# A change to a kernel

A Trainium2 kernel in raw Bass. Each change is traced through the code before it is run; then its result is given, and at the end why.

## The inputs

The reference program's inputs, by name, type and shape:

~~~text
x: float32 [2500, 512]
src: int32 [40000]
dst: int32 [40000]
edge_type_10: int32 [40000]
edge_weight: float32 [40000]
L0_gnn_Wq: float32 [2, 512, 512]
L0_gnn_bq: float32 [2, 512]
L0_gnn_Wk: float32 [2, 512, 512]
L0_gnn_bk: float32 [2, 512]
L0_gnn_Wv: float32 [2, 512, 512]
L0_gnn_bv: float32 [2, 512]
L0_gnn_Ws: float32 [2, 512, 512]
L0_gnn_bs: float32 [2, 512]
L0_gnn_W1: float32 [512, 1024]
L0_gnn_b1: float32 [1024]
L0_gnn_W2: float32 [1024, 512]
L0_gnn_b2: float32 [512]
L0_gnn_ln_g: float32 [512]
L0_gnn_ln_b: float32 [512]
~~~

## The kernel

This version passes the check below. Parts that the changes do not touch are left out, as marked.

~~~python
import concourse.bass as bass
from concourse import mybir
from contextlib import ExitStack
F32 = mybir.dt.float32
F32R = mybir.dt.float32r
U8 = mybir.dt.uint8
BF16 = mybir.dt.bfloat16
I32 = mybir.dt.int32
ALU = mybir.AluOpType
ACT = mybir.ActivationFunctionType
AX = mybir.AxisListType
P = 128
NODES, EDGES, C, HEADS, LAYERS = 2500, 40000, 512, 8, 2
HID = 2 * C
D = C // HEADS
KC = C // P
# ... lines 17 to 23 left out
FINE = FINE_ROWS + BLOCKS - 1
FINE_GROUPS = -(-FINE // P)
FINE_TABLE = FINE_GROUPS * P
# ... lines 27 to 51 left out
BIASES = 4
KEY_BIAS = slice(96, 98)
# ... lines 54 to 70 left out
class Phase:
    def __init__(self, nc, stack, tag):
        self.nc, self.stack, self.tag, self.sems = nc, stack, tag, []
    def sb(self, name, shape, dt=F32):
        return self.stack.enter_context(self.nc.sbuf_tensor(f"{self.tag}_{name}", shape, dt))
    def ps(self, name, shape):
        return self.stack.enter_context(self.nc.psum_tensor(f"{self.tag}_{name}", shape, F32))
# ... lines 78 to 122 left out
def first_keys(nc, k):
    with ExitStack() as stack:
# ... lines 125 to 128 left out
        rows_raw, rows_lo = ph.sb("rows_raw", [P, C]), ph.sb("rows_lo", [P, C], F32R)
# ... lines 130 to 132 left out
        raw = ph.sb("raw", [P, 2, KC, C])
        flat_xt = lambda b, part: xt[:, b % XS, part].rearrange("p c n -> p (c n)")
        matrices = (k.Wk, k.Wq, k.Wv, k.Ws)
        split_at = (w_k, k.wq, k.w_v, k.w_skip)
        bias_rows = (k.bq, k.bv, k.bs)
        half = lambda i: slice(i * KC // 2, (i + 1) * KC // 2)
# ... lines 139 to 149 left out
        before, sizes_before = ph.sb("before", [P, BLOCKS, BLOCKS]), ph.sb("sizes_before", [P, 2, BLOCKS, BLOCKS])
        number, at_entry = ph.sb("number", [P, FINE_GROUPS]), ph.sb("at_entry", [P, FINE_GROUPS])
        mixed_i = ph.sb("mixed_i", [P, 2, FINE_GROUPS], I32)
        mixed, skipped, lone = ph.sb("mixed", [P, 2, FINE_GROUPS]), ph.sb("skipped", [P, FINE_GROUPS]), ph.sb("lone", [P, FINE_GROUPS])
        WHAT, OWNERS = (4, 3), (2 * BLOCKS, BLOCKS)
        begun, active = ([ph.sb(f"{name}{u}", [P, FINE_GROUPS, n]) for u, n in enumerate(OWNERS)] for name in ("begun", "active"))
        of_block = [ph.sb(f"of_block{u}", [P, n, OWNERS[u]]) for u, n in enumerate(WHAT)]
        picked = [ph.sb(f"picked{u}", [P, FINE_GROUPS, n, OWNERS[u]]) for u, n in enumerate(WHAT)]
        of_entry = [ph.sb(f"of_entry{u}", [P, FINE_GROUPS, n]) for u, n in enumerate(WHAT)]
        block_lo, row_no, row_i = ([ph.sb(f"{name}{u}", [P, FINE_GROUPS], t) for u in range(2)]
                                   for name, t in (("block_lo", F32), ("row_no", F32), ("row_i", I32)))
        src_i, sdst_i = ph.sb("src_i", [P, FINE_GROUPS, P], I32), ph.sb("sdst_i", [P, FINE_GROUPS, P], I32)
        src_f, sdst_f, local, inside = (ph.sb(n, [P, FINE_GROUPS, P]) for n in ("src_f", "sdst_f", "local", "inside"))
        local8 = ph.sb("local8", [P, FINE_GROUPS, P], U8)
# ... lines 164 to 167 left out
        fine_src_i, fine_dst_i = fine(0).bitcast(I32), fine(1).bitcast(I32)
        fine_src, fine_dst, fine_local, key = fine(2), fine(3), fine(4), fine(5)
# ... lines 170 to 174 left out
        marks = raw[:].rearrange("p u c n -> p (u c n)").bitcast(BF16)
# ... lines 176 to 189 left out
        k_hi, k_lo, w_hi, w_lo = (ph.sem(n) for n in ("k_hi", "k_lo", "w_hi", "w_lo"))
        bias_in, rows_in, rows_hi, rows_split, rows_put = (ph.sem(n) for n in ("bias_in", "rows_in", "rows_hi", "rows_split", "rows_put"))
# ... lines 192 to 196 left out
        rows_known, fine_in, edges_in, fine_cast, edges_cast = (
            ph.sem(n) for n in ("rows_known", "fine_in", "edges_in", "fine_cast", "edges_cast"))
# ... lines 199 to 209 left out
        def pair(which, g):
            n = 4 + which * FINE_GROUPS + g
# ... lines 212 to 214 left out
        mixed_ps = small[0:1, 2 * FINE_TABLE // TPS:2 * FINE_TABLE // TPS + 2 * FINE_GROUPS * MIXED_GROUP
                         ].rearrange("p (i n) -> p i n", i=2)
        def listed(g, n):
            return slice(g * P, min((g + 1) * P, n))
        with nc.Block(no_gpsimd_drain=True) as block:
            @block.sync
            def _(sp):
                w_rows = lambda i: matrices[i][0].rearrange("(c p) n -> p c n", p=P)
                sp.dma_start(dst_i[:], k.dst.rearrange("(p c) -> p c", p=P)).then_inc(dst_in, 16)
                for i in range(2):
                    sp.dma_start(raw[:, 0, half(i)], w_rows(0)[:, half(i)]).then_inc(k_raw_in[i], 16)
                sp.dma_start(raw[:, 1], w_rows(1)).then_inc(raw_in[1], 16)
                sp.dma_start(bias_k[:], k.bk[0].partition_broadcast(P)).then_inc(bias_in, 16)
                for i, b in enumerate(bias_rows):
                    sp.dma_start(rows_raw[32 * i:32 * i + 1, :], b[0:1, :]).then_inc(rows_in, 16)
                for b in range(BLOCKS):
                    if b == 2:
                        sp.wait_ge(k_lo, 2)
                        sp.dma_start(raw[:, 0], w_rows(2)).then_inc(raw_in[2], 16)
                    if b == 16:
                        sp.wait_ge(rows_split, 1)
                        for i in range(len(bias_rows)):
                            sp.dma_start(k.bias[32 * i + 1:32 * i + 2, :].bitcast(F32), rows_lo[32 * i:32 * i + 1, :].bitcast(F32)
                                         ).then_inc(rows_put, 16)
                    if b == 4:
                        sp.wait_ge(w_lo, 1)
                        sp.dma_start(raw[:, 1], w_rows(3)).then_inc(raw_in[3], 16)
                    sp.wait_ge(lo_ready, b + 1)
                    sp.dma_start(k.xt_d[b * P:(b + 1) * P, :], xt[:, b % XS].rearrange("p a c n -> p (a c n)").bitcast(F32)
                                 ).then_inc(xt_stored[b % XS], 16)
                    sp.wait_ge(out_done, b + 1)
                    sp.dma_start(k.k_d[b * P:(b + 1) * P, :], k_out[:, b % KS, :]).then_inc(k_stored[b % KS], 16)
                    if b == TABLES_AT:
                        sp.wait_ge(local_known, 1)
                        for g in range(FINE_GROUPS):
                            sp.dma_start(k.local_d[g * P * P:(g + 1) * P * P].rearrange("(p e) -> p e", p=P),
                                         local8[:, g, :]).then_inc(local_out, 16)
                    if b == BLOCKS - 2:
                        sp.wait_ge(fresh_known, 1)
                        sp.dma_start(k.fresh_d, fresh).then_inc(k.marks_out, 16)
                        sp.wait_ge(others_known, 1)
                        sp.dma_start(k.others_d[0], of_first).then_inc(k.marks_out, 16)
                sp.wait_ge(others_known, 2)
                sp.dma_start(k.others_d[1], of_last).then_inc(k.marks_out, 16)
                for u in range(XS):
                    sp.wait_ge(xt_stored[u], 16 * (BLOCKS // XS))
                for u in range(KS):
                    sp.wait_ge(k_stored[u], 16 * (BLOCKS // KS))
                sp.wait_ge(rows_put, 16 * len(bias_rows))
                sp.wait_ge(local_out, 16 * FINE_GROUPS)
            @block.gpsimd
            def _(pool):
                pool.wait_ge(w_hi, 1)
                nc.gpsimd.tensor_tensor(k.wq[1][:], raw[:, 1], k.wq[0][:].bitcast(F32), ALU.subtract).then_inc(w_lo, 1)
                nc.gpsimd.memset(k.edge[:], 0.0).then_inc(edge_cleared, 1)
                pool.wait_ge(rows_known, 1)
                for g in range(FINE_GROUPS):
                    at = bass.IndirectOffsetOnAxis(ap=row_i[1][:, g:g + 1], axis=0)
                    nc.gpsimd.indirect_dma_start(fine_src_i[:, g, :], None,
# ... lines 274 to 279 stand in the diff
                    nc.gpsimd.indirect_dma_start(src_i[:, g, :], None,
# ... lines 281 to 289 stand in the diff
                pool.wait_ge(edge_cleared, 1)
            @block.tensor
            def _(pe):
                def turn(b):
                    u, at = b % 2, b % XS
                    pe.wait_ge(x_in[at], 16 * (b // XS + 1))
                    if b >= 2:
                        pe.wait_ge(lo_ready, b - 1)
                    for c in range(KC):
                        last = nc.tensor.transpose(xt_ps[u][:, c * P:(c + 1) * P], x[:, at, c * P:(c + 1) * P], k.ident[:])
                    last.then_inc(turned, 1)
                def turn_tables():
                    pe.wait_ge(fine_cast, 2)
                    pe.wait_ge(keys_known, 1)
                    for g in range(FINE_GROUPS):
                        nc.tensor.matmul(place_ps[:, g * P:(g + 1) * P], of_entry[1][:, g, 0:1], k.ident[:], start=True, stop=True)
                    for which, table in enumerate((fine_src, key)):
                        for g in range(FINE_GROUPS):
                            last = nc.tensor.transpose(fine_pair(which, g), table[:, g, :], k.ident[:])
                    last.then_inc(tables_turned, 1)
                def turn_steps():
                    pe.wait_ge(edges_cast, 2)
                    pe.wait_ge(own_known, 1)
                    pe.wait_ge(keys_copied, QUARTS)
                    for i in range(2):
                        for g in range(FINE_GROUPS):
                            n, m = P // TPS, MIXED_GROUP
                            nc.tensor.matmul(rows_ps[:, i, g * n:(g + 1) * n], of_entry[0][:, g, i:i + 1],
                                             k.ident[:, 0:P:TPS], start=True, stop=True)
                            nc.tensor.matmul(mixed_ps[:, i, g * m:(g + 1) * m], of_entry[0][:, g, i:i + 1],
                                             k.ident[:, 1:P:TPS * BODY], start=True, stop=True)
                    for which, table in enumerate((src_f, local)):
                        for g in range(FINE_GROUPS):
                            last = nc.tensor.transpose(pair(which, g), table[:, g, :], k.ident[:])
                    last.then_inc(steps_turned, 1)
                def turn_keys(n):
                    if n == 0:
                        pe.wait_ge(keys_ready, 1)
                        pe.wait_ge(src_taken, 1)
                    if n >= 2:
                        pe.wait_ge(keys_copied, n - 1)
                    for g in range(n * QUART, min((n + 1) * QUART, CT)):
                        last = nc.tensor.transpose(key_ps[:, n % 2, (g % QUART) * P:(g % QUART + 1) * P],
                                                   key8_all[:, g * P:(g + 1) * P], k.ident[:])
# ... lines 334 to 369 left out
            def _(act):
# ... lines 371 to 378 left out
                def weight_high(i):
                    act.wait_ge(raw_in[i], 16)
                    nc.scalar.activation(split_at[i][0][:], raw[:, i % 2], ACT.Copy).then_inc(w_hi, 1)
                def copy_keys(n):
                    at = slice(n * QUART * P, min((n + 1) * QUART, CT) * P)
                    act.wait_ge(keys_turned, n + 1)
                    nc.scalar.copy(key_s[:, at], key_ps[:, n % 2, 0:at.stop - at.start]).then_inc(keys_copied, 1)
                def take_sources():
                    act.wait_ge(tables_turned, 1)
                    for g in range(FINE_GROUPS):
# ... lines 389 to 394 left out
                def take_step_sources():
                    act.wait_ge(steps_turned, 1)
                    for g in range(FINE_GROUPS):
                        at = listed(g, SCORED)
                        nc.scalar.copy(k.step_src[:, at], pair(0, g)[:, 0:at.stop - at.start])
                for b in range(XS):
                    load_x(b)
                high_part(0)
                for i in range(2):
                    act.wait_ge(k_raw_in[i], 16)
                    nc.scalar.activation(w_k[0][:, half(i)], raw[:, 0, half(i)], ACT.Copy).then_inc(k_hi, 1)
                high_part(1)
                weight_high(1)
                act.wait_ge(rows_in, 16 * len(bias_rows))
                for i in range(len(bias_rows)):
                    at = slice(32 * i, 32 * i + 1)
                    last = nc.scalar.activation(k.bias[at, :], rows_raw[at, :], ACT.Copy)
                last.then_inc(rows_hi, 1)
                for b in range(2, BLOCKS):
                    high_part(b)
                    if b == 2:
                        for ready in (0, 1):
                            load_x(ready + XS)
                    if b + XS < BLOCKS:
                        load_x(b + XS)
                    if b in (6, 8):
                        weight_high(b // 2 - 1)
                    if b == TABLES_AT + 2:
                        take_sources()
                    if b == TABLES_AT + 3:
                        spread_keys()
                    if b == STEPS_AT + 1:
                        take_step_sources()
                    for n in keys_at(b - 1):
                        copy_keys(n)
            @block.vector
            def _(dve):
                v = nc.vector
                link = chain(dve, steps)
                numbers = k.iota_row[:, 0:BLOCKS]
                def low_part(b):
                    dve.wait_ge(hi_ready, b + 1)
                    v.tensor_tensor(flat_xt(b, 1), xt_ps[b % 2][:], flat_xt(b, 0).bitcast(F32), ALU.subtract).then_inc(lo_ready, 1)
                def take_keys(b):
                    u = b % KS
                    if b == 0:
                        dve.wait_ge(bias_in, 16)
                    if b >= KS:
                        dve.wait_ge(k_stored[u], 16 * (b // KS))
                    dve.wait_ge(product, b + 1)
                    v.tensor_tensor(k_out[:, u, :], out_ps[b % 2][:], bias_k[:], ALU.add).then_inc(out_done, 1)
                def low_rows():
                    dve.wait_ge(rows_hi, 1)
                    for i in range(len(bias_rows)):
                        at = slice(32 * i, 32 * i + 1)
                        last = v.tensor_tensor(rows_lo[at, :], rows_raw[at, :], k.bias[at, :].bitcast(F32), ALU.subtract)
                    last.then_inc(rows_split, 1)
                def count_below(first, stop):
                    for b in range(first, stop):
                        last = v.tensor_scalar(below[:, b, :], dst_f[:], float(b * P), 0.0, ALU.is_lt, ALU.add,
                                               accum_out=count[:, b:b + 1])
                    return last
                SHIFT = P.bit_length() - 1
                def sizes():
                    dve.wait_ge(summed, 1)
                    link(v.tensor_copy(start[:], small[:, 0:BLOCKS + 1]))
                    v.tensor_copy(start_i[:], start[:])
                    v.tensor_tensor(passed[:], start[:, 1:], start[:, 0:BLOCKS], ALU.is_gt)
                    link(v.tensor_scalar(stop[:], start[:, 1:], float((1 << SHIFT) - 1), None, ALU.add))
                    link(v.tensor_scalar(rows_i[:], start_i[:, 0:BLOCKS], SHIFT, None, ALU.logical_shift_right))
                    link(v.tensor_copy(first[:], rows_i[:]))
                    link(v.tensor_copy(rows_i[:], stop[:]))
                    link(v.tensor_scalar(rows_i[:], rows_i[:], SHIFT, None, ALU.logical_shift_right))
                    link(v.tensor_copy(stop[:], rows_i[:]))
                    link(v.tensor_tensor(size[:], stop[:], first[:], ALU.subtract))
                    link(v.tensor_tensor(size[:], size[:], passed[:], ALU.mult))
                square = lambda a, axis: a.unsqueeze(axis).to_broadcast([P, BLOCKS, BLOCKS])
                def ranks():
                    v.tensor_copy(rows_i[:], size[:])
                    link(v.scalar_tensor_tensor(rank[:], size[:], float(P), numbers, ALU.mult, ALU.subtract))
                    link(v.tensor_tensor(before[:], square(rank[:], 1), square(rank[:], 2), ALU.is_gt))
                    v.tensor_reduce(place[:], before[:], AX.X, ALU.add)
                def begins_of_blocks():
                    link(v.tensor_tensor(sizes_before[:, 0], before[:], square(size[:], 1), ALU.mult))
                    link(v.tensor_reduce(begins[:], sizes_before[:, 0], AX.X, ALU.add))
                    link(v.tensor_tensor(ends_at[:], begins[:], size[:], ALU.add))
                def active_blocks(u, at, first_at, stop_at):
                    by_group = lambda a: a.unsqueeze(1).to_broadcast([P, FINE_GROUPS, OWNERS[u]])
                    at = at.unsqueeze(2).to_broadcast([P, FINE_GROUPS, OWNERS[u]])
                    v.tensor_tensor(begun[u][:], by_group(first_at), at, ALU.is_le)
                    link(v.tensor_tensor(active[u][:], by_group(stop_at), at, ALU.is_gt))
                    link(v.tensor_tensor(active[u][:], active[u][:], begun[u][:], ALU.mult))
                def pick(u, at):
                    n = WHAT[u]
                    for g in range(FINE_GROUPS):
                        last = v.tensor_tensor(picked[u][:, g], active[u][:, g].unsqueeze(1).to_broadcast([P, n, OWNERS[u]]),
                                               of_block[u][:], ALU.mult)
                    link(last)
                    link(v.tensor_reduce(of_entry[u][:].rearrange("p g i -> p (g i)"),
                                         picked[u][:].rearrange("p g i b -> p (g i) b"), AX.X, ALU.add))
                    link(v.tensor_tensor(row_no[u][:], of_entry[u][:, :, n - 2], at, ALU.add))
                    link(v.tensor_scalar(row_no[u][:], row_no[u][:], float(FINE_ROWS - 1), 0.0, ALU.min, ALU.max))
                    v.tensor_copy(row_i[u][:], row_no[u][:]).then_inc(rows_known, 1)
                    v.tensor_scalar(block_lo[u][:], of_entry[u][:, :, n - 1], float(BLOCKS * P), None, ALU.add).then_inc(lo_known, 1)
                def tiles_of_places():
                    for g in range(FINE_GROUPS):
                        last = v.tensor_scalar(number[:, g:g + 1], k.iota_col[:], float(g * P), None, ALU.add)
                    v.tensor_copy(of_block[1][:, 0, :], place[:])
                    v.tensor_tensor(of_block[1][:, 1, :], first[:], begins[:], ALU.subtract)
# ... lines 504 to 506 left out
                def lone_tiles():
# ... lines 508 to 512 left out
                    link(v.tensor_tensor(share[:, 0], size[:], share[:, 1], ALU.subtract))
# ... lines 514 to 526 left out
                def entries_of_steps():
                    m = TPS * BODY
                    for u in range(2):
                        last = v.tensor_scalar(mixed[:, u], number[:], float(m - TPS + TPS * u), None, ALU.add)
                    link(last)
                    link(v.tensor_copy(mixed_i[:], mixed[:]))
                    link(v.tensor_scalar(mixed_i[:], mixed_i[:], m.bit_length() - 1, None, ALU.logical_shift_right))
                    link(v.tensor_copy(mixed[:], mixed_i[:]))
                    v.tensor_scalar(skipped[:], mixed[:, 0], pairs[:, 0:1], float(-TPS), ALU.min, ALU.mult)
                    v.tensor_scalar(lone[:], mixed[:, 0], pairs[:, 0:1], None, ALU.is_lt)
                    link(v.tensor_tensor(mixed[:, 1], mixed[:, 1], mixed[:, 0], ALU.subtract))
                    link(v.tensor_tensor(lone[:], lone[:], mixed[:, 1], ALU.mult))
                    link(v.tensor_scalar(mixed[:, 0], mixed[:, 0], float(TPS - m + TPS), float(-LONE), ALU.mult, ALU.add))
                    link(v.tensor_tensor(lone[:], lone[:], mixed[:, 0], ALU.mult))
                    link(v.scalar_tensor_tensor(at_entry[:], number[:], float(LONE), skipped[:], ALU.add, ALU.add))
                    link(v.tensor_tensor(at_entry[:], at_entry[:], lone[:], ALU.add))
                def rows_of_steps():
                    u_of = lambda n: of_block[0][:, n, :].rearrange("p (u b) -> p u b", u=2)
                    both = lambda a: a.unsqueeze(1).to_broadcast([P, 2, BLOCKS])
                    v.tensor_scalar(u_of(0), both(numbers), order[:, 0:1], None, ALU.subtract)
                    link(v.tensor_tensor(u_of(2), share_first[:], share_begins[:], ALU.subtract))
                    v.tensor_scalar(u_of(3), both(numbers), float(P), float(-BLOCKS * P), ALU.mult, ALU.add)
                    link(v.tensor_tensor(sizes_before[:, 0, 0, :], begins[:], first[:], ALU.subtract))
                    link(v.tensor_tensor(u_of(1), u_of(2), both(sizes_before[:, 0, 0, :]), ALU.add))
                    flat = lambda a: a[:].rearrange("p u b -> p (u b)")
                    active_blocks(0, at_entry[:], flat(share_begins), flat(share_ends))
                    pick(0, at_entry[:])
# ... lines 554 to 561 left out
                    link(v.tensor_reduce(order[:], before[:], AX.X, ALU.add))
                    v.tensor_copy(k.order_row[:], order[0:1, :])
                def own_edges(out, dst, inside, lo, groups):
                    for g in range(groups):
                        last = v.tensor_scalar(out[:, g, :], dst[:, g, :], lo[:, g:g + 1], None, ALU.subtract)
                    link(last)
                    link(v.tensor_scalar(inside, out, 0.0, None, ALU.is_ge))
                    link(v.scalar_tensor_tensor(inside, out, float(P), inside, ALU.is_lt, ALU.mult))
                def only_own(out, of, inside, none):
                    link(v.scalar_tensor_tensor(out, of, float(-none), inside, ALU.add, ALU.mult))
                    return v.tensor_scalar(out, out, float(none), None, ALU.add)
                def own_tiles():
                    dve.wait_ge(fine_cast, 1)
                    dve.wait_ge(lo_known, 1)
                    own_edges(fine_local, fine_dst, inside[:], block_lo[1], FINE_GROUPS)
                def tile_numbers():
                    link(only_own(fine_local, fine_local, inside[:], NONE))
                    v.tensor_copy(local8[:], fine_local).then_inc(local_known, 1)
                    link(only_own(key, fine_dst, inside[:], -1))
                    dve.sem_inc(keys_known, 1)
                def own_steps():
                    dve.wait_ge(edges_cast, 1)
                    dve.wait_ge(lo_known, 2)
                    own_edges(local[:], sdst_f[:], inside[:], block_lo[0], FINE_GROUPS)
                def step_numbers():
                    only_own(local[:], local[:], inside[:], NONE).then_inc(own_known, 1)
                def take_tables():
                    dve.wait_ge(tables_turned, 1)
                    v.tensor_copy(k.place_row[:], place_ps[:, 0:SCORED])
                    for g in range(FINE_GROUPS):
                        last = v.tensor_copy(key_table[:, g * P:(g + 1) * P], fine_pair(1, g))
                    last.then_inc(tables_taken, 1)
                def take_steps():
                    dve.wait_ge(steps_turned, 1)
                    v.tensor_copy(k.block_row[:], rows_ps[:, 0, 0:LISTED])
                    v.tensor_copy(k.score_row[:], rows_ps[:, 1, 0:LISTED])
                    v.tensor_copy(k.mixed_block[:], mixed_ps[:, 0, 0:MIXED])
                    v.tensor_copy(k.mixed_score[:], mixed_ps[:, 1, 0:MIXED])
                    for g in range(FINE_GROUPS):
                        at = listed(g, SCORED)
                        v.tensor_copy(k.local_t[:, at], pair(1, g)[:, 0:at.stop - at.start])
                def mark_starts():
                    dve.wait_ge(keys_copied, QUARTS)
                    v.memset(starts[:, 0:1], 0.0)
# ... lines 606 to 611 stand in the diff
                def mark_first():
                    v.tensor_scalar(of_first, key_s, ends[:, 0:1], -BIG, ALU.not_equal, ALU.mult).then_inc(others_known, 1)
                def mark_last():
                    v.tensor_scalar(of_last, key_s, ends[:, 1:2], -BIG, ALU.not_equal, ALU.mult).then_inc(others_known, 1)
                def link_chunks():
                    dve.wait_ge(ends_turned, 1)
                    v.tensor_copy(row_first[:], key_ps[0:1, 0, 0:P].rearrange("p (c h) -> p h c", h=HEADS))
                    for t in (goes_on, k.link_f, k.link_b, k.seed_b):
                        v.memset(t[:], 0.0)
                    link(v.tensor_copy(row_last[:], key_ps[0:1, 0, P:2 * P].rearrange("p (c h) -> p h c", h=HEADS)))
                    v.tensor_tensor(whole_chunk[:], row_first[:], row_last[:], ALU.is_equal)
                    link(v.tensor_tensor(goes_on[:, :, 1:], row_first[:, :, 1:], row_last[:, :, 0:CHUNKS - 1], ALU.is_equal))
                    a, b = slice(1, CHUNKS), slice(0, CHUNKS - 1)
                    v.tensor_tensor(k.link_f[:, :, a], goes_on[:, :, a], whole_chunk[:, :, b], ALU.mult)
                    v.tensor_tensor(k.link_b[:, :, b], goes_on[:, :, a], whole_chunk[:, :, a], ALU.mult)
                    v.tensor_copy(k.seed_b[:, :, b], goes_on[:, :, a])
# ... lines 628 to 636 stand in the diff
                    elif b == 3:
                        ranks()
                        begins_of_blocks()
                    elif b == 4:
# ... lines 641 to 666 stand in the diff
                        mark_first()
                    elif b == 17:
                        mark_last()
                        take_steps()
                    elif b == 18:
                        link_chunks()
                dve.wait_ge(dst_in, 16)
                link(v.tensor_copy(dst_f[:], dst_i[:]))
                count_below(0, 6)
                low_part(0)
                for i in range(2):
                    dve.wait_ge(k_hi, i + 1)
                    v.tensor_tensor(w_k[1][:, half(i)], raw[:, 0, half(i)], w_k[0][:, half(i)].bitcast(F32),
                                    ALU.subtract).then_inc(k_lo, 1)
                low_part(1)
                count_below(6, BLOCKS + 1).then_inc(counted, 1)
                for b in range(BLOCKS):
                    if 1 <= b < BLOCKS - 1:
                        low_part(b + 1)
                    take_keys(b)
                    between(b)
        ph.give_back()
def side_product(nc, out, xt, w, bias, ones, c, n):
    if c == KC:
        return nc.tensor.matmul(out, ones, bias, start=False, stop=True)
    a, b = ((0, 0), (0, 1), (1, 0))[n]
    return nc.tensor.matmul(out, xt[:, a, c, :], w[b][:, c, :], start=c == 0 and n == 0, stop=False)
def gather_rows(nc, k, pool, table, rows, sources, index, held, first_index, wait_index, asked, arrived, rows_used, used, steps,
                begun=0, unrolled=0):
    n = HALF * TPS
    turns = index.shape[1]
    halves = steps // HALF
    nc.gpsimd.tensor_copy(index[:, 0:held, :], sources[:, 0:held * n].rearrange("p (h n) -> p h n", n=n)).then_inc(first_index, 1)
    pool.wait_ge(first_index, 1)
    def gather_half(half, turn, times, n_steps=HALF):
        wait_index(half, turn, times)
        for s in range(n_steps):
            count = used(turn, times, s)
            if not isinstance(count, int) or count > 0:
                pool.wait_ge(rows_used, count)
            pool.sem_inc(asked, 1)
            for t in range(TPS):
                at = bass.IndirectOffsetOnAxis(ap=index[:, turn, s * TPS + t:s * TPS + t + 1], axis=0)
                nc.gpsimd.indirect_dma_start(rows(turn, times, s)[:, t, :], None, table, at).then_inc(arrived(turn, times, s), 16)
# ... lines 711 to 720 left out
def score(nc, k, layer):
    with ExitStack() as stack:
# ... lines 723 to 731 left out
        if later:
            with ExitStack() as early:
                early.enter_context(nc.sbuf_tensor("score_pad", [P, BLOCKS * 2 * C - 2 * KC * C], F32))
# ... lines 735 to 756 left out
        if later:
            w_raw_in = [ph.sem("w_raw_in0"), ph.sem("w_raw_in1")]
            w_hi, w_lo = ph.sem("w_hi"), ph.sem("w_lo")
            matrices, split_at = (k.Wv, k.Ws), (k.w_v, k.w_skip)
# ... lines 761 to 763 left out
        with nc.Block(no_gpsimd_drain=True) as block:
# ... lines 765 to 851 left out
            def _(pe):
                pe.sem_inc(q_ready, RING)
                def product(item, u, half):
# ... lines 855 to 857 left out
                    if i == 0:
                        if which == 0:
                            pe.wait_ge(q_split, half + 1)
                        elif which == 1:
# ... lines 862 to 864 left out
                        if later and which > 0:
                            pe.wait_ge(w_lo, which)
                    at = slice(32 * which, 32 * which + 2)
                    ins = side_product(nc, out[:], xt[:, u], w, k.bias[at, :], k.ones[at, :].bitcast(F32R), c, n)
# ... lines 869 to 897 left out
                for i in range(SIDE):
                    c, n = (KC, 0) if i == SIDE - 1 else (i // 3, i % 3)
                    last = side_product(nc, new_q[:], xt[:, 0], k.wq, k.bias[0:2, :], k.ones[0:2, :].bitcast(F32R), c, n)
# ... lines 901 to 907 left out
            def _(dve):
# ... lines 909 to 920 left out
                def q_low(place):
                    dve.wait_ge(q_high, place + 1)
                    nc.vector.tensor_tensor(q_at(place, 1), new_q[:], q_at(place, 0).bitcast(F32), ALU.subtract
# ... lines 924 to 935 left out
                def weight_low(i):
                    dve.wait_ge(w_hi, i + 1)
                    nc.vector.tensor_tensor(split_at[i][1][:], w_raw[:, i], split_at[i][0][:].bitcast(F32), ALU.subtract
                                            ).then_inc(w_lo, 1)
                def body(it, sides, weights=False):
                    for h in range(len(sides)):
# ... lines 942 to 946 left out
                        for s in range(steps):
# ... lines 948 to 952 left out
                            if weights and h == 0 and s in (0, 2):
                                weight_low(s // 2)
# ... lines 955 to 968 left out
            def _(act):
# ... lines 970 to 976 left out
                def one_hot(pair, part, slot, times):
                    act.wait_ge(local_in[part], 16 * times)
                    nc.scalar.activation(hot[:, slot, :], local[:, part, :], ACT.Square, bias=k.iota_col[:, 0:1], scale=-1.0
                                         ).then_inc(squared, 1)
                    act.wait_ge(squared, pair + 1)
                    nc.scalar.activation(hot[:, slot, :], hot[:, slot, :].bitcast(F32), ACT.Relu, bias=k.ones[:, 0:1], scale=-1.0
                                         ).then_inc(hot_ready, 1)
                def weight_high(i):
                    act.wait_ge(w_raw_in[i], 16)
                    nc.scalar.activation(split_at[i][0][:], w_raw[:, i], ACT.Copy).then_inc(w_hi, 1)
# ... lines 987 to 1015 left out
def last_stage(nc, k, ph):
# ... lines 1017 to 1035 left out
    w_hi, w2_lo = ph.sem("w2_hi"), ph.sem("w2_lo")
# ... lines 1037 to 1106 left out
    def gpsimd(pool):
# ... lines 1108 to 1114 left out
        def h_low(g):
            for f in range(FC):
                pool.wait_ge(h_taken, 2 * (FC * g + f + 1))
                nc.gpsimd.tensor_tensor(h_lo[:, f, :], h_all[:, f % 2, :], h_hi[:, f, :].bitcast(F32),
                                        ALU.subtract).then_inc(h_split, 1)
# ... lines 1120 to 1128 left out
    def vector(dve):
# ... lines 1130 to 1161 left out
        def last_norms(pair):
# ... lines 1163 to 1165 left out
            for n, b in enumerate(pair):
                at = z[:, b % ZS, :]
                known[n] = mark(v.scalar_tensor_tensor(at, at, z_mean_var[:, b % 2, 0:1], gain, ALU.subtract, ALU.mult))
# ... lines 1169 to 1181 left out
            for n, b in enumerate(pair):
                at = z[:, b % ZS, :]
                v.tensor_scalar(at, at, z_mean_var[:, b % 2, 0:1], z_scale[:, 1, b % 2:b % 2 + 1],
                                ALU.subtract, ALU.mult).then_inc(out_ready, 1)
        for i in range(2):
            dve.wait_ge(w_hi, i + 1)
            at = slice(i * KC, (i + 1) * KC)
            v.tensor_tensor(w2[1][:, at], c.w2_raw[:, at], w2[0][:, at].bitcast(F32), ALU.subtract).then_inc(w2_lo, 1)
# ... lines 1190 to 1196 left out
    def w2_high(act, i):
        act.wait_ge(c.w2_in, 16)
        act.wait_ge(*c.all_weighed)
        at = slice(i * KC, (i + 1) * KC)
        nc.scalar.activation(w2[0][:, at], c.w2_raw[:, at], ACT.Copy).then_inc(w_hi, 1)
    def scalar(act, last_block):
        roots = [0]
        def root(scale, mean_var):
            roots[0] += 1
            act.wait_ge(var_known, roots[0])
            nc.scalar.activation(scale[:, 0], mean_var[:, :, 1], ACT.Sqrt, bias=k.eps[:, 0:1]).then_inc(std_known, 1)
        def h_high(g, f):
# ... lines 1209 to 1212 left out
            nc.scalar.activation(h_all[:, f % 2, :], h_ps[f % 2], ACT.Relu, bias=c.b1[:, f:f + 1]).then_inc(h_taken, 1)
            nc.scalar.activation(h_hi[:, f, :], h_ps[f % 2], ACT.Relu, bias=c.b1[:, f:f + 1]).then_inc(h_taken, 1)
# ... lines 1215 to 1225 left out
    def tensor(pe, turn_last):
# ... lines 1227 to 1239 left out
        def result(g, i):
# ... lines 1241 to 1243 left out
            at = slice(i * P, (i + 1) * P)
# ... lines 1245 to 1263 left out
def soften_collect(nc, k, layer, scored):
    more = layer + 1 < LAYERS
    with ExitStack() as stack:
# ... lines 1267 to 1292 left out
        if more:
            w_k = [ph.sb(f"w_k_{part}", [P, KC, C], F32R) for part in ("hi", "lo")]
            with ExitStack() as once:
                raw = once.enter_context(nc.sbuf_tensor("coll_raw", [P, 2, KC // 2, C], F32))
                rows_raw = once.enter_context(nc.sbuf_tensor("coll_rows_raw", [BIASES, C], F32))
                rows_hi, rows_lo = (once.enter_context(nc.sbuf_tensor(f"coll_rows_{part}", [BIASES, C], F32R)) for part in ("hi", "lo"))
# ... lines 1299 to 1301 left out
            half_rows = lambda i: slice(i * KC // 2, (i + 1) * KC // 2)
            matrices, split_at = (k.Wk, k.Wq), (w_k, k.wq)
            bias_rows = (k.bq, k.bv, k.bs, k.bk)
# ... lines 1305 to 1349 left out
        if more:
            raw_in = [ph.sem("raw_in0"), ph.sem("raw_in1")]
            w_hi, w_lo = ph.sem("w_hi"), ph.sem("w_lo")
            rows_in, rows_high, rows_split, rows_put = (ph.sem(n) for n in ("rows_in", "rows_high", "rows_split", "rows_put"))
            product, k_taken = ph.sem("product"), ph.sem("k_taken")
            k_stored = [ph.sem(f"k_stored{u}") for u in range(2)]
        else:
            raw_in, w2_in = [ph.sem("raw_in0"), ph.sem("raw_in1")], ph.sem("w2_in")
            w_hi, w_lo, columns_in = ph.sem("w_hi"), ph.sem("w_lo"), ph.sem("columns_in")
# ... lines 1359 to 1423 left out
        if not more:
# ... lines 1425 to 1429 left out
            k.coll.all_taken, k.coll.w1_split, k.coll.all_weighed = (e_taken, HALVES), (w_lo, KC), (ev_dve, weighed_by(STEPS - 1))
            mlp = last_stage(nc, k, ph)
        with nc.Block(no_gpsimd_drain=more) as block:
# ... lines 1433 to 1448 left out
            def _(sp):
# ... lines 1450 to 1458 left out
                def load_raw(m, i):
                    w = matrices[m][layer + 1].rearrange("(c p) n -> p c n", p=P)
                    sp.dma_start(raw[:, i], w[:, half_rows(i)]).then_inc(raw_in[i], 16)
# ... lines 1462 to 1476 left out
                def blocks_in(half, turn, times=None):
                    if times is not None:
                        load_when_free(half + (TURNS - 1), turn + TURNS - 1, times)
                    elif half + TURNS - 1 < HALVES:
# ... lines 1481 to 1489 left out
                if not more:
# ... lines 1491 to 1496 left out
                    def norms_in(half, turn, times=None):
                        if times is not None:
                            load_when_free(half + (TURNS - 1), turn + TURNS - 1, times)
                        elif half + TURNS - 1 < HALVES:
# ... lines 1501 to 1522 left out
                    sp.wait_ge(w_lo, KC)
# ... lines 1524 to 1536 left out
                else:
# ... lines 1538 to 1541 left out
                    for i, b in enumerate(bias_rows):
                        sp.dma_start(rows_raw[i:i + 1, :], b[layer + 1:layer + 2, :]).then_inc(rows_in, 16)
                    for i in range(2):
                        sp.wait_ge(w_lo, i + 1)
                        load_raw(1, i)
                    sp.wait_ge(rows_split, 1)
                    for i in range(BIASES):
                        for part, at in ((rows_hi, 32 * i), (rows_lo, 32 * i + 1)):
                            sp.dma_start(k.bias[at:at + 1, :].bitcast(F32), part[i:i + 1, :].bitcast(F32)).then_inc(rows_put, 16)
# ... lines 1551 to 1570 left out
            def _(pe):
# ... lines 1572 to 1586 left out
                for n in range(QUARTS + 1):
                    if n < QUARTS:
                        at = slice(n * QUART * P, min((n + 1) * QUART, CT) * P)
# ... lines 1590 to 1609 left out
                def key_product(j, u, items):
                    for i in items:
# ... lines 1612 to 1615 left out
                        last = side_product(nc, out_ps[u], xt[:, u], w_k, k.bias[KEY_BIAS, :], k.ones[KEY_BIAS, :].bitcast(F32R), c, m)
# ... lines 1617 to 1665 left out
            def _(dve):
# ... lines 1667 to 1672 left out
                for piece in PIECES:
                    at = slice(piece[0], piece[-1] + 1)
# ... lines 1675 to 1677 left out
                for n, piece in enumerate(PIECES):
                    at = slice(piece[0] * P, (piece[-1] + 1) * P)
# ... lines 1680 to 1689 left out
                a, b = slice(1, CHUNKS), slice(0, CHUNKS - 1)
# ... lines 1691 to 1702 left out
                quarters = [slice(g * P, min(g + QUART, CT) * P) for g in range(0, CT, QUART)]
# ... lines 1704 to 1744 left out
                def weight_low(m, i):
                    dve.wait_ge(w_hi, 2 * m + i + 1)
                    if more:
                        hi, lo = (part[:, half_rows(i)] for part in split_at[m])
                        source = raw[:, i]
                    else:
                        hi, lo = (part[:, 2 * m + i] for part in w1)
                        source = w1_raw[:, 2 * m + i]
                    v.tensor_tensor(lo, source, hi.bitcast(F32), ALU.subtract).then_inc(w_lo, 1)
                def rows_low():
                    dve.wait_ge(rows_high, 1)
                    v.tensor_tensor(rows_lo[:], rows_raw[:], rows_hi[:].bitcast(F32), ALU.subtract).then_inc(rows_split, 1)
                def assemble(j, own, part):
                    sums_at, total = (block_sums(own)[:, at] for at in (slice(0, C), slice(C, AGG)))
# ... lines 1759 to 1762 left out
                    elif part == 1:
# ... lines 1764 to 1771 left out
                def low_part(j, u):
                    dve.wait_ge(hi_ready, j + 1)
                    v.tensor_tensor(flat_xt(u, 1), xt_ps, flat_xt(u, 0).bitcast(F32), ALU.subtract).then_inc(lo_ready, 1)
# ... lines 1775 to 1786 left out
                def order_of_last_stage():
# ... lines 1788 to 1794 left out
                    v.tensor_tensor(step[:, 0:BLOCKS - 1], up[:, 1:BLOCKS], up[:, 0:BLOCKS - 1], ALU.subtract)
# ... lines 1796 to 1814 left out
                def body(it, blocks, weights, n_steps=BODY, lows=(False, False)):
                    last = n_steps < BODY
                    for s in range(n_steps):
# ... lines 1818 to 1832 left out
                        if more and weights and at in (2, 4):
                            weight_low(h, at // 2 - 1)
                        if not more and weights and h == 1 and at % 2 == 0:
                            weight_low(at // 4, at // 2 % 2)
# ... lines 1837 to 1890 left out
            def _(act):
# ... lines 1892 to 1899 left out
                for n in range(QUARTS + 1):
                    if n < QUARTS:
                        at = slice(n * QUART * P, min((n + 1) * QUART, CT) * P)
# ... lines 1903 to 1914 left out
                def one_hot(pair, it, s):
# ... lines 1916 to 1920 left out
                    for i in range(n):
                        ins = nc.scalar.activation(hot[:, slot, i, :], k.iota_row[:], ACT.Square, bias=local_now[:, bass.ds(pair * n + i, 1)], scale=-1.0)
                    ins.then_inc(squared, 1)
                    act.wait_ge(squared, pair - (HOTS - 2))
                    nc.scalar.activation(hot[:, slot], hot[:, slot], ACT.Relu, bias=k.ones[:, 0:1], scale=-1.0).then_inc(hot_ready, 1)
                def weight_high(m, i):
                    act.wait_ge(raw_in[i], 16 * (m + 1))
                    if more:
                        nc.scalar.activation(split_at[m][0][:, half_rows(i)], raw[:, i], ACT.Copy).then_inc(w_hi, 1)
                    else:
                        act.wait_ge(ev_dve, weighed_by(SWITCH - 1))
                        nc.scalar.activation(w1[0][:, 2 * m + i], w1_raw[:, 2 * m + i], ACT.Copy).then_inc(w_hi, 1)
                def rows_up():
                    act.wait_ge(rows_in, 16 * BIASES)
                    nc.scalar.activation(rows_hi[:], rows_raw[:], ACT.Copy).then_inc(rows_high, 1)
# ... lines 1936 to 1943 left out
                def root(j):
                    act.wait_ge(var_known, j + 1)
                    nc.scalar.activation(y_scale[:, 0:1], mean_var[:, 1:2], ACT.Sqrt, bias=k.eps[:, 0:1]).then_inc(std_known, 1)
                def normalise(j):
# ... lines 1948 to 1950 left out
                    nc.scalar.activation(n_rows[:], x[:], ACT.Identity, bias=y_scale[:, 2:3], scale=y_scale[:, 1:2]).then_inc(n_ready, 1)
                def gain_and_shift(j):
                    act.wait_ge(x_turned, j + 1)
                    for c in range(KC):
                        at = xt_ps[:, c * P:(c + 1) * P]
                        last = nc.scalar.activation(at, at, ACT.Identity, bias=columns[:, 1, c:c + 1], scale=columns[:, 0, c:c + 1])
# ... lines 1957 to 2047 left out
def graph_attention(nc, x, src, dst, Wq, bq, Wk, bk, Wv, bv, Ws, bs, W1, b1, W2, b2, ln_g, ln_b, out):
# ... lines 2049 to 2059 left out
    with ExitStack() as stack:
# ... lines 2061 to 2067 left out
        with ExitStack() as graph:
# ... lines 2069 to 2077 left out
            k.bias = gr.sb("bias", [P, C], F32R)
# ... lines 2079 to 2114 left out
~~~

## The check

Each version is built for the chip and then run in the instruction-level simulator with its race detector on. The run must end, and the outputs must be finite and agree with the reference within bounds. A version can fail by a data race, a semaphore race, a deadlock, NaN or inf, wrong values, a read of memory that it has not written, or a refusal by the build. The simulator fills memory that was never written with NaN and refuses most reads of bytes that still belong to an earlier tile.

## Change 1, to the kernel above

~~~diff
--- before.py
+++ after.py
@@ -274,6 +274,13 @@
                                                  k.src.rearrange("r (t e) -> (r t) e", e=P), at).then_inc(fine_in, 16)
                     nc.gpsimd.indirect_dma_start(fine_dst_i[:, g, :], None,
                                                  k.dst.rearrange("(r e) -> r e", e=P), at).then_inc(fine_in, 16)
+                pool.wait_ge(fine_in, 16 * 2 * FINE_GROUPS)
+                nc.gpsimd.tensor_copy(fine_dst, fine_dst_i).then_inc(fine_cast, 1)
+                nc.gpsimd.tensor_copy(fine_src, fine_src_i).then_inc(fine_cast, 1)
+                for i in (2, 3):
+                    pool.wait_ge(w_hi, i)
+                    nc.gpsimd.tensor_tensor(split_at[i][1][:], raw[:, i % 2], split_at[i][0][:].bitcast(F32),
+                                            ALU.subtract).then_inc(w_lo, 1)
                 pool.wait_ge(rows_known, 2)
                 for g in range(FINE_GROUPS):
                     at = bass.IndirectOffsetOnAxis(ap=row_i[0][:, g:g + 1], axis=0)
@@ -281,9 +288,6 @@
                                                  k.src.rearrange("r (t e) -> (r t) e", e=P), at).then_inc(edges_in, 16)
                     nc.gpsimd.indirect_dma_start(sdst_i[:, g, :], None,
                                                  k.dst.rearrange("(r e) -> r e", e=P), at).then_inc(edges_in, 16)
-                pool.wait_ge(fine_in, 16 * 2 * FINE_GROUPS)
-                nc.gpsimd.tensor_copy(fine_dst, fine_dst_i).then_inc(fine_cast, 1)
-                nc.gpsimd.tensor_copy(fine_src, fine_src_i).then_inc(fine_cast, 1)
                 pool.wait_ge(edges_in, 16 * 2 * FINE_GROUPS)
                 nc.gpsimd.tensor_copy(sdst_f[:], sdst_i[:]).then_inc(edges_cast, 1)
                 nc.gpsimd.tensor_copy(src_f[:], src_i[:]).then_inc(edges_cast, 1)
@@ -606,6 +610,7 @@
                     v.memset(starts[:, SLOTS:SLOTS + 1], 0.0)
                     link(v.tensor_tensor(starts[:, 1:SLOTS], key_s[:, 1:SLOTS], key_s[:, 0:SLOTS - 1], ALU.not_equal))
                 def scale_starts():
+                    dve.wait_ge(w_lo, 3)
                     v.tensor_scalar(fresh, starts, -BIG, None, ALU.mult).then_inc(fresh_known, 1)
                     v.tensor_copy(ends[:, 0:1], key_s[:, 0:1])
                     link(v.tensor_copy(ends[:, 1:2], key_s[:, SLOTS - 1:SLOTS]))
@@ -628,9 +633,6 @@
                     link(v.tensor_copy(k.seed_f[:], goes_on[:]))
                     for t in (k.link_f, k.link_b, k.seed_f, k.seed_b):
                         v.tensor_scalar(t[:], t[:], -1.0, BIG, ALU.add, ALU.mult)
-                def weight_low(i):
-                    dve.wait_ge(w_hi, i)
-                    v.tensor_tensor(split_at[i][1][:], raw[:, i % 2], split_at[i][0][:].bitcast(F32), ALU.subtract)
                 def between(b):
                     if b == 2:
                         sizes()
@@ -641,26 +643,26 @@
                         tiles_of_places()
                     elif b == 5:
                         order_of_blocks()
+                    elif b == 6:
                         lone_tiles()
-                    elif b == 6:
-                        entries_of_steps()
-                        rows_of_steps()
                     elif b == 7:
                         own_tiles()
                     elif b == 8:
                         tile_numbers()
-                    elif b in (9, 11):
-                        weight_low(b // 2 - 2)
+                    elif b == 9:
+                        entries_of_steps()
                     elif b == 10:
                         take_tables()
+                    elif b == 11:
+                        rows_of_steps()
                     elif b == 12:
                         scores_of_steps()
+                    elif b == 13:
+                        low_rows()
+                    elif b == 14:
                         own_steps()
-                    elif b == 13:
+                    elif b == 15:
                         step_numbers()
-                    elif b == 14:
-                        low_rows()
-                    elif b == 15:
                         mark_starts()
                     elif b == 16:
                         scale_starts()
~~~

### Trace

1. Hunks in order.
- Pool: the `fine_in` wait and both `fine_cast` copies move ahead of `rows_known >= 2`. New subtracts for i = 2, 3 read `raw[:, i % 2]` and `split_at[i][0]`, write `split_at[i][1]`, wait on `w_hi` and increment `w_lo`.
- Pool: the old `fine_cast` block is removed.
- `scale_starts` gains `dve.wait_ge(w_lo, 3)`.
- DVE `weight_low` is removed, with its `w_hi` waits.
- `between`: `lone_tiles` 5→6, `entries_of_steps` 6→9, `rows_of_steps` 6→11, `low_rows` 14→13, `own_steps` 12→14, `step_numbers` 13→15.

2. `w_hi`. ACT increments it in `weight_high(1)`, at b = 6 (6//2−1 = 2) and at b = 8 (i = 3), giving 1, 2, 3. Pool's `wait_ge(w_hi, i)` therefore follows the write of `split_at[i][0]` and ACT's `raw_in[i]` wait. Both operands are SBUF tensors; `raw` comes from `ph.sb`. No PSUM operand reaches GpSimd.

3. `w_lo`. Pool alone increments it: 1 for Wq, 2 for Wv, 3 for Ws. SP's `wait_ge(w_lo, 1)` at b = 4 guards the load of Ws into `raw[:, 1]`. Could a later increment meet it? Increment 3 depends on that load. Increment 2 sits behind `rows_known >= 1` and `fine_in` 16·2·FINE_GROUPS, after the Wq subtract on the same queue. The Trainium skill, GPSIMD Engine Reference, says each core starts its next instruction only after its share of the previous one, and an instruction completes when all eight cores are done. The first increment is therefore Wq's.

4. Reuse of `raw` as `marks`. The new wait in `scale_starts` points to `fresh` lying in `marks`. The layout (lines 176 to 189) is left out.
- `fresh` is written at b = 16 after `w_lo >= 3`.
- `of_first` follows in the same trip and `of_last` at b = 17, both behind that wait.
- `starts` is written in `mark_starts` at b = 15, before the wait. Is it ordered after Pool's reads of `raw`? It waits for `keys_copied >= QUARTS`. In the same trip, just before it, `step_numbers` follows `own_steps` (b = 14), which waits for `edges_cast >= 1`. Pool issues that copy after both subtracts, so by the per-core order of step 3 the reads are finished.

5. `key_s`, `key8_all` and `key_table`. ACT writes `key_s` in `copy_keys`, and DVE writes `key_table` at b = 10. If either lay in `raw`, Pool's later subtract could overlap it. Their definitions are left out. In the old code `take_tables` (b = 10) ran before `weight_low(3)` (b = 11) read `raw[:, 1]`, and after `weight_low(2)` (b = 9) read `raw[:, 0]`. That excludes `raw[:, 1]` for `key_table` but not `raw[:, 0]`. The printed lines show no such alias.

6. Can Pool and DVE wait on each other?
- Pool needs `rows_known` 1, from `pick(1)` around b = 4, and `fine_cast` 1 follows. `own_tiles` at b = 7 now gets it without `rows_known` 2, which is necessary because `rows_of_steps` moved to b = 11.
- `w_hi` 3 needs ACT at b = 8, and `high_part(8)` needs PE `turn(8)` with `lo_ready >= 7`, which `low_part(6)` gives at DVE trip 5.
- `raw_in[3]` needs SP at b = 4, after `out_done` 4.
- `rows_known` 2 comes at b = 11, then the gathers and `edges_cast`, consumed at b = 14.
None of these points back to Pool's later work.

7. `own_known` is now given at b = 15, and PE's `turn_steps` waits for it. If PE placed `turn_steps` before product 15, `take_keys(15)` would stall ahead of `step_numbers`. `turn_steps` also waits for `keys_copied >= QUARTS`, the value `mark_starts` takes at b = 15, and `take_steps` runs at b = 17. This fits a position at or after product 15. STEPS_AT and the PE loop are left out. `low_rows` at b = 13 gives `rows_split` to SP at b = 16, earlier than before.

8. Shared DVE scratch.
- `inside` is used by the fine tables at b = 7 and 8, then by the steps at b = 14 and 15, with no interleaving.
- `rows_of_steps` overwrites `sizes_before[:, 0, 0, :]` after `lone_tiles` (b = 6), as in the old order.
- `at_entry` (b = 9) is written before b = 11, and `pairs` and `share` come from b = 6.
- `lo_known` reaches 1 from `pick(1)` and 2 from `pick(0)` at b = 11, so the wait at b = 7 can only be met by the first.
- `scores_of_steps` still runs one or more trips after `rows_of_steps`.

9. Same-engine neighbours.
- `lone_tiles` no longer sits directly before `entries_of_steps`. Linked instructions in b = 7 and 8 lie between them.
- `step_numbers` reads `local` and `inside`, whose last writes in `own_edges` are linked.
- `mark_starts` touches other names than the unlinked `own_known` instruction before it.
- On Pool, the subtracts read nothing the preceding copies wrote, and the two subtracts use separate halves and outputs.

10. Completion before the phase ends. `k.w_v` and `k.w_skip` lows are read in `score`. DVE's `w_lo >= 3` observes both writes despite `no_gpsimd_drain=True`.

11. Weighing. No fault appears in the printed lines. The riskiest new access is Pool's read of `raw[:, 1]` against the `marks` writes. It is closed by `dve.wait_ge(w_lo, 3)`, and for `starts` by `dve.wait_ge(edges_cast, 1)`. The remaining risks are an unseen alias of `raw` (a data race) and the position of `turn_steps` (a deadlock). The version is expected to pass.

Verdict before the run: it passes the check (chance of passing: 66 in 100).

### Result

The version passed the check.

## Why change 1 passed

A near version failed with a data race:

~~~text
RaceCondition: Serialization hazard (Pool instruction with Q7 core 2 reading SBUF partitions 32-47 then Pool instruction with Q7 core 0 reading SBUF partitions 32-47): the earlier instruction is Pool instruction #8 and engine Pool is only synchronized with Pool instructions through #7 when the current instruction issues; two Q7 cores both reading, or both writing, the same 16 SBUF partitions at the same time can corrupt data and hang the Pool engine (seen on trn2 hardware). Make the Pool engine wait for the earlier instruction's completion before it issues the current one.
Earlier instruction:
[cut]
~~~

From that version to this one:

~~~diff
--- before.py
+++ after.py
@@ -268,9 +268,4 @@
                 nc.gpsimd.tensor_tensor(k.wq[1][:], raw[:, 1], k.wq[0][:].bitcast(F32), ALU.subtract).then_inc(w_lo, 1)
                 nc.gpsimd.memset(k.edge[:], 0.0).then_inc(edge_cleared, 1)
-                pool.wait_ge(rows_hi, 1)
-                for i in range(len(bias_rows)):
-                    at = slice(32 * i, 32 * i + 1)
-                    last = nc.gpsimd.tensor_tensor(rows_lo[at, :], rows_raw[at, :], k.bias[at, :].bitcast(F32), ALU.subtract)
-                last.then_inc(rows_split, 1)
                 pool.wait_ge(rows_known, 1)
                 for g in range(FINE_GROUPS):
@@ -453,4 +448,10 @@
                     dve.wait_ge(product, b + 1)
                     v.tensor_tensor(k_out[:, u, :], out_ps[b % 2][:], bias_k[:], ALU.add).then_inc(out_done, 1)
+                def low_rows():
+                    dve.wait_ge(rows_hi, 1)
+                    for i in range(len(bias_rows)):
+                        at = slice(32 * i, 32 * i + 1)
+                        last = v.tensor_tensor(rows_lo[at, :], rows_raw[at, :], k.bias[at, :].bitcast(F32), ALU.subtract)
+                    last.then_inc(rows_split, 1)
                 def count_below(first, stop):
                     for b in range(first, stop):
@@ -657,4 +658,6 @@
                     elif b == 12:
                         scores_of_steps()
+                    elif b == 13:
+                        low_rows()
                     elif b == 14:
                         own_steps()
~~~

The most exposed access is Pool's read of `raw[:, i % 2]` in the two new subtracts, because `marks` reuses `raw`. `dve.wait_ge(w_lo, 3)` orders `scale_starts`, `mark_first` and `mark_last` after it. `mark_starts` lies behind `dve.wait_ge(edges_cast, 1)`. Which of their outputs lie in `marks` is set in left-out lines.

The near version shows a second limit on moving work to Pool. It ran the three `rows_lo` subtracts there, at start partitions 0, 32 and 64, with no Pool wait on the preceding Pool instructions. The rule comes from the message: two Q7 cores reading the same 16 partitions at once can corrupt data and hang the engine, so Pool must wait for the earlier instruction's completion. Cores count from the operand's start partition, so the row at partition 32 runs on core 0. Instruction #8 read partitions 32-47 with core 2, which means a start at 0. The message is cut before it names #8. Among the printed Pool lines ahead of that row, only the full-height `k.wq[1]` subtract reads those partitions: the `memset` only writes, and the row at partition 0 covers one partition. `pool.wait_ge(rows_hi, 1)` waits on ScalarE and says nothing about #8.

This version keeps `low_rows` on VectorE, as the kernel before the change did, and only moves it to `b == 13`. The new subtracts take full-height operands from partition 0 (`raw` is `[P, 2, KC, C]`), so the core-to-partition map stays fixed. Behaviour on a chip: not run.

The trace in hindsight. Steps 3, 4 and 6 decided it: the `w_lo` count, the waits before the `marks` writes, and `fine_cast` ahead of `rows_known` 2. No step's numbers are false. Step 9 is wrong that `lone_tiles` used to sit directly before `entries_of_steps`: in the old order `low_part(7)` and `take_keys(6)` already stood between them. Step 9 checked the Pool neighbours for shared data but not for start partitions, the property that failed the near version. The subtracts start at partition 0, so its finding stands. Steps 4, 5 and 7 rested on left-out lines, and step 8 on the partly left-out `lone_tiles` for `pairs`. In the simulator, the pass settles both open doubts: no alias of `raw` raced, and `turn_steps` does not deadlock on `own_known` given at b = 15.

To carry over. When work moves onto Pool, check the start partition of each new Pool compute operand against the Pool instructions before it.
